# A change to a kernel

A Trainium2 kernel in raw Bass. Each change is traced through the code before it is run; then its result is given, and at the end why.

## The inputs

The reference program's inputs, by name, type and shape:

~~~text
x: float32 [16, 128, 256]
ctx_512: float32 [16, 128, 64]
L0_attn_w_qkv: float32 [768, 256]
L0_attn_wo: float32 [256, 256]
L0_attn_lambda_q1: float32 [16]
L0_attn_lambda_q2: float32 [16]
L0_attn_lambda_k1: float32 [16]
L0_attn_lambda_k2: float32 [16]
L0_attn_gamma: float32 [256]
L0_attn_beta: float32 [256]
L0_ffn_w_router: float32 [8, 256]
L0_ffn_wg: float32 [8, 640, 256]
L0_ffn_wu: float32 [8, 640, 256]
L0_ffn_wd: float32 [8, 256, 640]
L0_ffn_sg: float32 [2, 640, 256]
L0_ffn_su: float32 [2, 640, 256]
L0_ffn_sd: float32 [2, 256, 640]
~~~

## The kernel

This version passes the check below. Parts that the changes do not touch are left out, as marked.

~~~python
from contextlib import ExitStack
import concourse.bass as bass
from concourse import mybir
F32 = mybir.dt.float32
F16 = mybir.dt.float16
ALU = mybir.AluOpType
ACT = mybir.ActivationFunctionType
AX = mybir.AxisListType
P = 128
B, S, E = 16, 128, 256
T = B * S
EC = E // P
HEADS = 16
KV, GRP = 8, 4
SUB, SD = 32, 8
CTX = KV * SD
SLOTS = 32
USED = 3 * SD
NC, NI = SUB // 4, 4
FILLS = 8
WSCALE = 256.0
INIT_LAMBDA = 0.8
LN_EPS = 1e-5
NE, NSH, TOPK, I = 8, 2, 2, 640
NX = NE + NSH
IC = I // P
PW = EC * I
HALVES = ((0, 3), (3, 5))
G = 4
NG, GT = B // G, G * P
STEPS = NSH * IC
# ... lines 32 to 38 stand in the diff
         ("am", 1, 1), ("am", 1, 2), ("am", 1, 3), ("am", 1, 4), ("am", 1, 5), ("am", 1, 6), ("am", 1, 7),
         ("cm", 3, 0), ("cm", 3, 1))),
    (2, (("ae", 2, 0), ("ae", 2, 1), ("ae", 2, 2), ("ae", 2, 3), ("ae", 2, 4), ("ae", 2, 5), ("ae", 2, 6),
         ("ae", 2, 7), ("ce", 4, 0), ("ce", 4, 1), ("ce", 4, 2), ("ce", 4, 3), ("ce", 4, 4), ("ce", 4, 5),
         ("ce", 4, 6), ("ce", 4, 7))),
    (1, (("aqT", 1, 0), ("akT", 1, 0), ("v", 1, 0), ("xT", 0, 0), ("qk", 0, 0), ("are", 1, 0))),
    (1, (("rt", 7, 0), ("cre", 4, 0), ("x2T", 6, 0), ("ckT", 3, 0), ("cqT", 3, 0))),
    (1, (("apv0", 2, 0), ("abk0", 2, 0), ("cpv0", 4, 0), ("cbk0", 4, 0))),
    (1, (("yT", 3, 0), ("cbk1", 5, 0), ("out", 3, 0), ("apv1", 2, 0), ("abk1", 2, 0), ("gm", 2, 0), ("cpv1", 4, 0))),
)
ITERATIONS = B + 7
class Steps:
    def __init__(self, sem, n, b, k=0):
        self.sem, self.n, self.b, self.k = sem, n, b, k
    def mark(self, ins):
        self.k += 1
        assert self.k <= self.n
        ins.then_inc(self.sem, 1)
    def wait(self, eng):
        eng.wait_ge(self.sem, self.b * self.n + self.k)
class Turns:
    def __init__(self, rings, readers):
        self.readers, self.at, self.last = readers, {}, {}
        for size, names in rings:
            order = [(x, n - s, f) for n in range(ITERATIONS) for x, s, f in names if 0 <= n - s < B]
            for i, key in enumerate(order):
                self.at[key] = i
                self.last[key] = order[i - size] if i >= size else None
    def place(self, name, b, f=0):
        return self.at[name, b, f]
    def wait(self, pe, name, b, f=0):
        key = self.last[name, b, f]
        if key:
            sem, per = self.readers[key[0]]
            pe.wait_ge(sem, per * key[1] + (key[2] + 1 if per == FILLS else per))
class Attention:
    pass
def build(nc, a, out):
    ctx = ExitStack()
    sems = ExitStack()
    with sems, ctx:
        def sb(name, shape, dt=F32):
            return ctx.enter_context(nc.sbuf_tensor(name, shape, dt))
        def sem(name):
            return sems.enter_context(nc.semaphore(name))
# ... lines 84 to 86 left out
        wsh = sb("wsh", [P, NSH, 3, 2, PW], F16)
        xin = sb("xin", [P, XR, RW])
        lg = sb("lg", [P, B, NE])
        id16, id32 = sb("id16", [P, P], F16), sb("id32", [P, P])
        mhalf, eps = sb("mhalf", [P, 1]), sb("eps", [P, 1])
        ps = ctx.enter_context(nc.psum_tensor("ps", [P, 8, 512], F32))
# ... lines 93 to 96 left out
        wq_hi, wq_lo = sb("wq_hi", [P, EC, 3 * E], F16), sb("wq_lo", [P, EC, 3 * E], F16)
        wo_hi, wo_lo = sb("wo_hi", [P, EC, E], F16), sb("wo_lo", [P, EC, E], F16)
        wr_hi, wr_lo = sb("wr_hi", [P, EC, NE], F16), sb("wr_lo", [P, EC, NE], F16)
        wr_st = sb("wr_st", [P, EC, NE])
        cos, sin = sb("cos", [P, HEADS]), sb("sin", [P, HEADS])
        mask4 = sb("mask4", [P, P], F16)
# ... lines 103 to 106 left out
        def attention_tiles(p, vheads):
            t = Attention()
            t.qs, t.ks = sb(p + "qs", [P, SUB, SLOTS], F16), sb(p + "ks", [P, SUB, SLOTS], F16)
            t.qm, t.qt, t.kt = (sb(p + n, [P, NC, P], F16) for n in ("qm", "qt", "kt"))
# ... lines 111 to 117 left out
            t.m = ps[:, 6:8, :]
# ... lines 119 to 131 left out
        a_one, c_one, a_out = ps[:, 4, :], ps[:, 5, :], ps[:, 7, :]
        A.xt_hi, A.xt_lo = sb("a_xt_hi", [P, EC, P], F16), sb("a_xt_lo", [P, EC, P], F16)
        A.yt_hi, A.yt_lo = sb("a_yt_hi", [P, EC, P], F16), sb("a_yt_lo", [P, EC, P], F16)
# ... lines 135 to 139 left out
        A.x2t_hi, A.x2t_lo = sb("a_x2t_hi", [P, EC, P], F16), sb("a_x2t_lo", [P, EC, P], F16)
# ... lines 141 to 161 left out
        def load_piece(sp, row, k):
            sp.dma_start(wst[:, k % 2, :], a["wx"][bass.ds(row, 1)].rearrange("o p n -> (o p) n")
                         ).then_inc(s_wst[k % 2], 16)
        def split_high(act, m, k, dst):
            act.wait_ge(s_wst[k % 2], 16 * (m + k // 2) + 16)
            act.activation(dst, wst[:, k % 2, :], ACT.Copy, scale=WSCALE).then_inc(s_xwhi, 1)
        def split_low(dve, m, k, dst, hi, half=None):
            if half != 1:
                dve.wait_ge(s_xwhi, m + 1)
            c = slice(0, PW) if half is None else slice(half * PW // 2, (half + 1) * PW // 2)
            ins = dve.scalar_tensor_tensor(out=dst[:, c], in0=wst[:, k % 2, c], scalar=WSCALE, in1=hi[:, c],
                                           op0=ALU.mult, op1=ALU.subtract)
            if half != 0:
                ins.then_inc(s_xwlo, 1)
# ... lines 176 to 185 left out
        def score_bank(t, kind, b, f):
            name = ("a" if t is A else "c") + kind
            return ps[:, (0 if kind == "m" else 2) + turns.place(name, b, f) % 2, :]
# ... lines 189 to 191 left out
        def _(sp):
            xv = a["x"].rearrange("(b p) c -> p b c", p=P)
            sp.dma_start(x_all[:, 0:1, :], xv[:, 0:1, :]).then_inc(s_x[0], 16)
            sp.dma_start(id32[:], a["id32"]).then_inc(s_id, 16)
            sp.dma_start(wq_st, a["wqkvT"].rearrange("(c p) n -> p c n", p=P)).then_inc(s_wq, 16)
            for dst, src in ((id16, "id16"), (cos, "cos"), (sin, "sin"), (mask4, "mask4"),
                             (grp8, "grp8"), (gam, "gamma"), (bet, "beta")):
                sp.dma_start(dst[:], a[src]).then_inc(s_const, 16)
            sp.dma_start(lam_in[:], a["lams"].rearrange("p (k n) -> p k n", k=4)).then_inc(s_const, 16)
            sp.dma_start(mhalf[:], a["mhalf"]).then_inc(s_const, 16)
            sp.dma_start(x_all[:, 1:4, :], xv[:, 1:4, :]).then_inc(s_x[1], 16)
            sp.dma_start(wo_st, a["woT"].rearrange("(c p) n -> p c n", p=P)).then_inc(s_w, 16)
            sp.dma_start(wr_st[:], a["wrT"].rearrange("(c p) n -> p c n", p=P)).then_inc(s_w, 16)
            sp.dma_start(ctx_all[:], a["ctx"].rearrange("(b p) c -> p b c", p=P)).then_inc(s_ctx, 16)
            sp.dma_start(x_all[:, 4:B, :], xv[:, 4:B, :]).then_inc(s_x[2], 16)
            sp.wait_ge(s_set, 4)
            for k in range(2):
                load_piece(sp, NE * 3 + k, k)
            sp.wait_ge(s_pset, 11)
            sp.dma_start(zero[:, E:E + 1], a["pad_row"]).then_inc(s_rowno, 16)
            sp.dma_start(x_row[:, :, E], a["acc_row"], allow_slow_non_contiguous=True).then_inc(s_rowno, 16)
            for k in range(2, NSH * 3):
                sp.wait_ge(s_xwlo, k - 1)
                load_piece(sp, NE * 3 + k, k)
            sp.wait_ge(s_rowno, 32)
            sp.dma_start(xs.rearrange("(n p) c -> p n c", p=P),
                         zero[:].unsqueeze(1).to_broadcast([P, TILES, RW])).then_inc(s_zero, 16)
            sp.wait_ge(s_zero, 16)
# ... lines 220 to 336 left out
        def _(act):
            act.wait_ge(s_wq, 16)
            act.activation(wq_hi[:], wq_st, ACT.Copy, scale=WSCALE).then_inc(s_whi, 1)
            def setup():
                act.wait_ge(s_w, 32)
                for hi, st in ((wo_hi, wo_st), (wr_hi, wr_st[:])):
                    act.activation(hi[:], st, ACT.Copy, scale=WSCALE).then_inc(s_whi, 1)
# ... lines 344 to 347 left out
            def x_high(b):
                act.wait_ge(A.s_xT, b + 1)
                act.activation(A.xt_hi[:], a_one[:, 0:E].rearrange("p (c n) -> p c n", c=EC),
                               ACT.Copy).then_inc(A.s_xhi, 1)
            def v_in(b):
                act.wait_ge(A.s_vp, b + 1)
                act.activation(A.v[:, :, 0:16], a_one[:, 0:E].rearrange("p (h d) -> p h d", d=16),
                               ACT.Copy, scale=1.0 / WSCALE).then_inc(A.s_vin, 1)
            def q_high(b):
# ... lines 357 to 359 left out
                act.activation(A.qs[:, :, 0:4 * SD].rearrange("p j (r two d) -> p j r two d", r=2, d=SD)[:, :, :, 0, :],
                               A.rq[:, 0:E].rearrange("p (j d) -> p j d", d=SD).unsqueeze(2)
                               .to_broadcast([P, SUB, 2, SD]), ACT.Copy).then_inc(A.s_qhi, 1)
            def k_high(b):
                act.activation(A.ks[:, :, 0:2 * SD].rearrange("p j (r d) -> p j r d", d=SD),
                               A.rq[:, E:2 * E].rearrange("p (j d) -> p j d", d=SD).unsqueeze(2)
                               .to_broadcast([P, SUB, 2, SD]), ACT.Copy).then_inc(A.s_khi, 1)
            def cross_q_high(b):
# ... lines 368 to 370 left out
                act.activation(C.qs[:, :, 0:4 * SD].rearrange("p j (r two d) -> p j r two d", r=2, d=SD)[:, :, :, 0, :],
                               x_all[:, b, :].rearrange("p (j d) -> p j d", d=SD).unsqueeze(2)
                               .to_broadcast([P, SUB, 2, SD]), ACT.Copy).then_inc(C.s_qhi, 1)
            def cross_k_high(b):
# ... lines 375 to 378 left out
                for r in range(2):
                    act.activation(C.ks[:].rearrange("p (g r) s -> p g r s", r=GRP)[:, :, :, r * SD:(r + 1) * SD],
                                   ctx_all[:, b, :].rearrange("p (g d) -> p g d", d=SD).unsqueeze(2)
                                   .to_broadcast([P, KV, GRP, SD]), ACT.Copy).then_inc(C.s_khi, 1)
            def qm_in(t, one, b):
                act.wait_ge(t.s_qT, b + 1)
                act.activation(t.qm[:].rearrange("p c n -> p (c n)"), one.bitcast(F16), ACT.Copy
                               ).then_inc(t.s_qm_in, 1)
            def kt_in(t, one, b):
# ... lines 388 to 390 left out
                act.activation(t.kt[:].rearrange("p c n -> p (c n)"), one.bitcast(F16), ACT.Copy
                               ).then_inc(t.s_kt_in, 1)
            def reqt_in(t, one, b):
                act.wait_ge(t.s_reT, b + 1)
                act.activation(t.qt[:].rearrange("p c n -> p (c n)"), one.bitcast(F16), ACT.Copy
# ... lines 396 to 400 left out
            def ot_in(t, b, k):
                act.wait_ge(t.s_pv, 2 * b + k + 1)
                act.activation(t.ot[:, k, :], t.m[:, k, :], ACT.Copy).then_inc(t.s_ot[k], 1)
            def y_high(b):
                act.wait_ge(A.s_ynT, b + 1)
                act.activation(A.yt_hi[:], a_out[:, 0:E].rearrange("p (c n) -> p c n", c=EC),
                               ACT.Copy).then_inc(A.s_yhi, 1)
            def x2_high(b):
                act.wait_ge(A.s_x2T, b + 1)
                act.activation(A.x2t_hi[:], c_one[:, 0:E].rearrange("p (c n) -> p c n", c=EC),
                               ACT.Copy).then_inc(A.s_x2hi, 1)
# ... lines 412 to 474 left out
        def _(dve):
# ... lines 476 to 515 left out
            def qm_in(t, one, b):
                dve.wait_ge(t.s_qT, b + 1)
                dve.tensor_copy(t.qm[:].rearrange("p c n -> p (c n)"), one.bitcast(F16)).then_inc(t.s_qm_in, 1)
            def kt_in(t, one, b):
# ... lines 520 to 522 left out
                dve.tensor_copy(t.kt[:].rearrange("p c n -> p (c n)"), one.bitcast(F16)).then_inc(t.s_kt_in, 1)
            def reqt_in(t, one, b):
                dve.wait_ge(t.s_reT, b + 1)
                dve.tensor_copy(t.qt[:].rearrange("p c n -> p (c n)"), one.bitcast(F16)).then_inc(t.s_reqt, 1)
# ... lines 527 to 676 left out
        def _(pe):
            pe.wait_ge(s_id, 16)
            def x_T(b):
# ... lines 680 to 682 left out
                for c in range(EC):
                    ins = pe.transpose(a_one[:, c * P:(c + 1) * P], x_all[:, b, c * P:(c + 1) * P], id32[:])
                ins.then_inc(A.s_xT, 1)
            def split_matmul(o, l_hi, l_lo, r_hi, r_lo, chunks):
                n = 0
                for c in range(chunks):
                    for l, r in ((l_hi, r_hi), (l_hi, r_lo), (l_lo, r_hi)):
                        ins = pe.matmul(o, l(c), r(c), start=(n == 0), stop=(n == 3 * chunks - 1))
                        n += 1
                return ins
# ... lines 693 to 704 left out
            def stack_T(src, one, s):
                s16 = src[:].rearrange("p (c i) s -> p c (i s)", i=NI)
                d16 = one.bitcast(F16)
                for c in range(NC):
                    ins = pe.transpose(d16[:, c * P:(c + 1) * P], s16[:, c, :], id16[:])
                ins.then_inc(s, 1)
# ... lines 711 to 724 left out
            def max_scores(t, b, f):
# ... lines 726 to 730 left out
                for j in range(NI):
                    c = NI * (f // 4) + j
                    ins = pe.matmul(score_bank(t, "m", b, f)[:, j * P:(j + 1) * P], t.qm[r, c, :], t.kt[r, c, :],
                                    start=True, stop=True)
                ins.then_inc(t.s_maxfill, 1)
            def exp_scores(t, b, f):
# ... lines 737 to 740 left out
                if t is A:
                    pe.matmul(o.rearrange("p (j n) -> p j n", j=NI), id16[:],
# ... lines 743 to 745 left out
                for j in range(NI):
                    c = NI * (f // 4) + j
                    ins = pe.matmul(o[:, j * P:(j + 1) * P], t.kt[r, c, :], t.qt[r, c, :],
                                    start=t is C, stop=True, skip_group_check=t is A)
                ins.then_inc(t.s_expfill, 1)
            def values_self(b, k):
# ... lines 752 to 755 left out
                for a_ in range(2):
                    for g in range(4):
                        r = 4 * a_ + g
                        i0, j = 2 * (r % 2), r // 2
                        ins = pe.matmul(
# ... lines 761 to 764 left out
                ins.then_inc(A.s_pv, 1)
            def values_cross(b, k):
# ... lines 767 to 770 left out
                for g in range(4):
                    ins = pe.matmul(
                        C.m[32 * g:32 * g + 32, k, :].rearrange("p (i n) -> p i n", i=4),
                        C.v[:, 4 * k + g, :], C.pt[:, 4 * k:4 * k + 4, g, :], start=True, stop=True)
                ins.then_inc(C.s_pv, 1)
            def back_T(t, b, k):
                pe.wait_ge(t.s_ot[k], b + 1)
                turns.wait(pe, ("abk" if t is A else "cbk") + str(k), b)
                for j in range(4):
                    ins = pe.transpose(t.m[:, k, j * P:(j + 1) * P], t.ot[:, k, j * P:(j + 1) * P], id32[:])
                ins.then_inc(t.s_backT, 1)
# ... lines 782 to 785 left out
            def y_T(b):
                pe.wait_ge(A.s_yn, 2 * b + 2)
                turns.wait(pe, "yT", b)
                for c in range(EC):
                    ins = pe.transpose(a_out[:, c * P:(c + 1) * P], A.yn[:, c * P:(c + 1) * P], id32[:])
                ins.then_inc(A.s_ynT, 1)
# ... lines 792 to 798 left out
            def x2_T(b):
                pe.wait_ge(x2_ready, b + 1)
                turns.wait(pe, "x2T", b)
                for c in range(EC):
                    ins = pe.transpose(c_one[:, c * P:(c + 1) * P], x_all[:, b, c * P:(c + 1) * P], id32[:])
                ins.then_inc(A.s_x2T, 1)
# ... lines 805 to 886 left out
                if live(n - 3):
                    stack_k(C, c_one, n - 3)
                if live(n - 4):
                    exp_scores(C, n - 4, 6)
                    exp_scores(C, n - 4, 7)
                if live(n - 1):
                    max_scores(A, n - 1, 7)
                if live(n):
                    project_qk(n)
                if live(n - 3):
                    stack_q(C, c_one, n - 3)
                if live(n - 2):
                    group_mean(n - 2)
                if live(n - 1):
                    restack(A, a_one, n - 1)
                if live(n - 4):
                    values_cross(n - 4, 1)
                if live(n - 3):
                    max_scores(C, n - 3, 0)
                    max_scores(C, n - 3, 1)
                if live(n - 4):
                    back_T(C, n - 4, 0)
            for n in range(ITERATIONS):
                body(n)
        attention.close()
        ctx.close()
        ctx = top
        experts(nc, a, out, ctx, sems, ps, x_all, x_row, wst, wsh, lg, id16, id32, xin, xs, acc,
                s_xwlo, load_piece, split_high, split_low)
def experts(nc, a, out, ctx, sems, ps, x_all, x_row, wst, wsh, lg, id16, id32, xin, xs, acc,
            s_xwlo, load_piece, split_high, split_low):
    def sb(name, shape, dt=F32):
        return ctx.enter_context(nc.sbuf_tensor(name, shape, dt))
    def sem(name):
        return sems.enter_context(nc.semaphore(name))
# ... lines 922 to 939 stand in the diff
    den, wgt = sb("den", [P, B]), [sb("wgt0", [P, B]), sb("wgt1", [P, B])]
    hits = sb("hits", [P, NE, B], F16)
    incl, slot = (early[1][:, k * BE:(k + 1) * BE].rearrange("p (e b) -> p e b", b=B) for k in (1, 2))
    te, off, end = sb("te", [P, NE]), sb("off", [P, NE]), sb("end", [P, NE])
    cmp1 = early[1][:, 3 * BE:3 * BE + NE * T // P].rearrange("p (e t) -> p e t", e=NE)
    cmp2 = early[0][:, 0:NE * NE].rearrange("p (e f) -> p e f", e=NE)
    cmp3 = early[0][:, NE * NE:NE * NE + TILES * NE].rearrange("p (t e) -> p t e", e=NE)
    slf = sb("slf", [P, B])
    sl = [sb("sl0", [P, B], U32), sb("sl1", [P, B], U32)]
    tef, tei = sb("tef", [P, TILES]), sb("tei", [P, TILES], I32)
    bn, mv = sb("e_bn", [P, B, 6]), sb("e_mv", [P, B, 2])
    BL = B // LOADS
    ve, rs, mr, mh = sb("e_ve", [P, BL]), sb("e_rs", [P, B]), sb("e_mr", [P, B]), sb("e_mh", [P, BL])
# ... lines 953 to 959 stand in the diff
    f_const, f_dve, f_nought = sem("f_const"), sem("f_dve"), sem("f_nought")
    f_neg, f_exp, f_hits, f_rank, f_slots, f_tiles = (
        sem("f_neg"), sem("f_exp"), sem("f_hits"), sem("f_rank"), sem("f_slots"), sem("f_tiles"))
    f_scat = [sem(f"f_scat{g}") for g in range(NG)]
    f_wcol, f_wgt, f_init = sem("f_wcol"), sem("f_wgt"), sem("f_init")
    f_gT, f_ghi, f_glo = sem("f_gT"), sem("f_ghi"), sem("f_glo")
    f_xin = [sem(f"f_xin{k}") for k in range(XR)]
    f_xT, f_xhi, f_xlo = sem("f_xT"), sem("f_xhi"), sem("f_xlo")
# ... lines 968 to 974 stand in the diff
    c_mh, c_var, c_ve, c_rs, c_mr, c_nmr, c_n, c_out = (sem("w_" + n_) for n_ in (
        "mh", "var", "ve", "rs", "mr", "nmr", "n", "out"))
    c_ld = [sem(f"w_ld{k}") for k in range(LOADS)]
    N_CONST = 7
    HR = STEPS * NG
    PPG = NE * 3 // NG
    first_piece = lambda g: STEPS - PPG if g == 0 else 0
    def routed_tiles(eng, unit):
        for k in range(TILES):
            unit(k, 0, 0, k)
    with nc.Block() as block:
        @block.sync
        def _(sp):
            for dst, src in ((rev, "rev"), (reset, "reset"), (tile_rows, "tile_rows"), (before, "before"),
                             (tile_no, "tile_no"), (above, "above"), (ones, "ones")):
                sp.dma_start(dst[:], a[src]).then_inc(f_const, 16)
            xsv = xs.rearrange("(n p) c -> n p c", p=P)
            rows = acc[P:P + T, :].rearrange("(b p) c -> p b c", p=P)
            def piece(q, s):
                sp.wait_ge(s_xwlo, NSH * 3 + q - 1)
                load_piece(sp, q, s)
            def first_sum(g):
                sp.wait_ge(f_gy, 2 * g + 2)
                sp.dma_start(rows[:, G * g:G * g + G, :], x_all[:, G * g:G * g + G, :]).then_inc(f_init, 16)
            for g in range(NG):
                for s in range(PPG):
                    piece(PPG * g + s, s)
                if g:
                    first_sum(g - 1)
            def load_tile(n):
                if n < XR:
                    if n == 0:
                        for g in range(NG):
                            sp.wait_ge(f_scat[g], 16 * TOPK * G)
                else:
                    sp.wait_ge(f_acc, 16 * (n - XR + 1))
                sp.dma_start(xin[:, n % XR, :], xsv[n]).then_inc(f_xin[n % XR], 16)
# ... lines 1012 to 1019 stand in the diff
            for k in range(LOADS):
                sp.wait_ge(c_n, BL * (k + 1))
                sp.dma_start(out[k * BL * P:(k + 1) * BL * P, :].rearrange("(b p) c -> p b c", p=P),
                             x_all[:, BL * k:BL * k + BL, :]).then_inc(c_out, 16)
            sp.wait_ge(c_out, 16 * LOADS)
        @block.gpsimd
        def _(pool):
            pool.memset(nought[:], 0.0).then_inc(f_nought, 1)
            pool.memset(mh[:], -0.5).then_inc(c_mh, 1)
            pool.wait_ge(f_wgt, TOPK)
            pool.wait_ge(f_slots, TOPK)
            def scatter(g, k, nth):
                bs = slice(G * g, G * g + G)
                if k:
                    pool.wait_ge(f_scat[g], 16 * G)
                pool.tensor_copy(x_row[:, bs, E + 1], wgt[k][:, bs]).then_inc(f_wcol, 1)
                pool.wait_ge(f_wcol, nth + 1)
                for b in range(G * g, G * g + G):
                    pool.indirect_dma_start(xs, bass.IndirectOffsetOnAxis(ap=sl[k][:, b:b + 1], axis=0),
                                            x_row[:, b, :], None).then_inc(f_scat[g], 16)
            for nth, (g, k) in enumerate(((0, 0), (1, 0), (0, 1), (2, 0), (1, 1), (3, 0), (2, 1), (3, 1))):
                scatter(g, k, nth)
            def add_tile(n):
                pool.wait_ge(f_y, n + 1)
                if n:
                    pool.wait_ge(f_acc, 16 * n)
                else:
                    pool.wait_ge(f_init, 16 * NG)
                row = xin[:, n % XR, E:E + 1].bitcast(U32)
                pool.indirect_dma_start(acc, bass.IndirectOffsetOnAxis(ap=row, axis=0), y_sb[:, n % 2, :], None,
                                        compute_op=ALU.add).then_inc(f_acc, 16)
            for n in range(TILES):
                add_tile(n)
            def power(k):
                pool.wait_ge(c_var, BL * (k + 1))
# ... lines 1055 to 1067 left out
        def _(act):
            act.wait_ge(f_neg, 1)
            act.activation(sg[:], sg[:], ACT.Exp, scale=-1.0).then_inc(f_exp, 1)
            def group_high(g):
                act.wait_ge(f_gT, g + 1)
                for c in range(EC):
                    act.activation(xg_hi[:, c, :], xgp[:, c, :], ACT.Copy).then_inc(f_ghi, 1)
            def tanh(h, k, n):
                act.wait_ge(f_up, h + 1)
                if not isinstance(h, int) or h >= 2:
                    act.wait_ge(f_hlo, h - 1)
                act.activation(th[:, k % 2, 0:n], gate[:, k % 2, 0:n], ACT.Tanh, scale=0.5 / WSCALE
                               ).then_inc(f_th, 1)
            def hidden_high(h, k, dst):
                act.wait_ge(f_hid, h + 1)
                act.activation(dst, th[:, k % 2, 0:dst.shape[-1]], ACT.Copy).then_inc(f_hhi, 1)
            def group(g):
                for s in range(STEPS):
                    h = STEPS * g + s
                    tanh(h, s, GT)
                    k = s - first_piece(g)
                    if 0 <= k < PPG:
                        split_high(act, NSH * 3 // 2 + PPG // 2 * g, k, wr[:, PPG * g + k, 0, :])
                    if s == STEPS - 1 and g < NG - 1:
                        group_high(g + 1)
                    hidden_high(h, s, ht_hi[:, s % 2, 0:GT])
            def norm(k):
                act.wait_ge(c_nmr, k + 1)
                for b in range(k * BL, (k + 1) * BL):
                    act.activation(x_all[:, b, :], x_all[:, b, :], ACT.Identity, bias=mr[:, b:b + 1],
                                   scale=rs[:, b:b + 1]).then_inc(c_n, 1)
            def y_out(n):
                act.wait_ge(f_down, n + 1)
                if n >= 2:
                    act.wait_ge(f_acc, 16 * (n - 1))
                act.activation(y_sb[:, n % 2, :], yr, ACT.Copy, scale=xin[:, n % XR, E + 1:E + 2]).then_inc(f_y, 1)
            def x_high(n, k):
                act.wait_ge(f_xT, n + 1)
                act.activation(xr_hi[:, k % 2, :, :].rearrange("p c n -> p (c n)"), xrp,
                               ACT.Copy).then_inc(f_xhi, 1)
            group_high(0)
            for g in range(NG):
                group(g)
            def unit(n, i, m, k):
                for half in range(2):
                    c0, c1 = HALVES[half]
# ... lines 1114 to 1127 stand in the diff
        @block.vector
        def _(dve):
            steps = Steps(f_dve, 200, 0)
            st = lambda ins: (steps.mark(ins), steps.wait(dve))
            def over_b(v, n):
                return v.unsqueeze(2).to_broadcast([P, B, n])
            def over_e(v, n):
                return v.unsqueeze(1).to_broadcast([P, n, v.shape[1]])
            def scores():
                dve.wait_ge(f_exp, 1)
                dve.wait_ge(f_const, 16 * N_CONST)
                st(dve.tensor_scalar(sg[:], sg[:], 1.0, None, ALU.add))
                st(dve.reciprocal(sg[:], sg[:]))
            def choose(k):
                st(dve.tensor_reduce(top[k][:], sg[:], AX.X, ALU.max))
                st(dve.tensor_tensor(key[:], sg[:], over_b(top[k][:], NE), ALU.is_ge))
                st(dve.tensor_tensor(key[:], key[:], over_e(rev[:], B), ALU.mult))
                st(dve.tensor_reduce(kmax[:], key[:], AX.X, ALU.max))
                st(dve.tensor_tensor(oh[k][:], key[:], over_b(kmax[:], NE), ALU.is_equal))
                if k == 0:
                    st(dve.scalar_tensor_tensor(out=sg[:], in0=oh[k][:], scalar=-2.0, in1=sg[:],
                                                op0=ALU.mult, op1=ALU.add))
                else:
                    dve.tensor_tensor(hits[:].rearrange("p e b -> p b e"), oh[0][:], oh[1][:],
                                      ALU.add).then_inc(f_hits, 1)
            def weights_of_choices():
                st(dve.tensor_tensor(den[:], top[0][:], top[1][:], ALU.add))
                st(dve.reciprocal(den[:], den[:]))
                for k in range(TOPK):
                    dve.scalar_tensor_tensor(out=wgt[k][:], in0=top[k][:], scalar=1.0 / WSCALE, in1=den[:],
                                             op0=ALU.mult, op1=ALU.mult).then_inc(f_wgt, 1)
            def ranks():
                dve.wait_ge(f_rank, 1)
                flat = lambda v: v.rearrange("p e b -> p (e b)")
                st(dve.tensor_tensor_scan(flat(incl), reset[:], total, 0.0, ALU.mult, ALU.add))
                st(dve.tensor_tensor(flat(slot), flat(incl), total, ALU.subtract))
# ... lines 1164 to 1179 left out
            def tile_experts():
                st(dve.tensor_tensor(cmp3[:], tile_no[:].unsqueeze(2).to_broadcast([P, TILES, NE]),
                                     over_e(end[:], TILES), ALU.is_ge))
# ... lines 1183 to 1185 left out
            def group_low(g):
                for c in range(EC):
                    dve.wait_ge(f_ghi, EC * g + c + 1)
                    dve.tensor_tensor(xg_lo[:, c, :], xgp[:, c, :], xg_hi[:, c, :], ALU.subtract
# ... lines 1190 to 1198 left out
            def hidden_low(h, k, dst, hi):
                dve.wait_ge(f_hhi, h + 1)
                dve.tensor_tensor(dst, th[:, k % 2, 0:dst.shape[-1]], hi, ALU.subtract).then_inc(f_hlo, 1)
# ... lines 1202 to 1205 left out
            def add_group(g):
                dve.wait_ge(f_gdown, g + 1)
                dve.wait_ge(f_scat[g], 16 * TOPK * G)
                for t in range(2):
                    xa = x_all[:, G * g + 2 * t:G * g + 2 * t + 2, :]
                    dve.scalar_tensor_tensor(out=xa, in0=ps[:, 4 + t, :].rearrange("p (b c) -> p b c", c=E),
                                             scalar=1.0 / WSCALE, in1=xa, op0=ALU.mult, op1=ALU.add
                                             ).then_inc(f_gy, 1)
            def piece_low(g, s, half):
                k = s - first_piece(g)
                if 0 <= k < PPG:
                    w = wr[:, PPG * g + k, :, :]
                    split_low(dve, NSH * 3 + PPG * g + k, k, w[:, 1, :], w[:, 0, :], half)
            def group(g, extra=None):
                for s in range(STEPS):
                    h = STEPS * g + s
                    swiglu(h, s, GT)
                    if s == STEPS - 1 and g < NG - 1:
                        group_low(g + 1)
                    piece_low(g, s, 0)
                    hidden_low(h, s, ht_lo[:, s % 2, 0:GT], ht_hi[:, s % 2, 0:GT])
                    if s == 0 and g:
                        add_group(g - 1)
                    piece_low(g, s, 1)
                    if extra:
                        extra(s)
            def routing(s):
                if s == 0:
                    scores()
                    choose(0)
                elif s == 1:
                    choose(1)
                elif s == 2:
                    weights_of_choices()
                elif s == 4:
                    ranks()
                elif s == 5:
                    offsets()
                elif s == 6:
                    slots()
                elif s == 7:
                    tile_experts()
            dve.tensor_scalar(sg[:], lg[:], -87.0, None, ALU.max).then_inc(f_neg, 1)
            group_low(0)
            group(0, extra=routing)
            for g in range(1, NG):
                group(g)
            def x_low(n, k):
                dve.wait_ge(f_xhi, n + 1)
# ... lines 1255 to 1268 stand in the diff
                    h = HR + 2 * n + half
# ... lines 1270 to 1279 stand in the diff
        def _(pe):
            def group_T(g):
                for t in range(G):
                    for c in range(EC):
                        ins = pe.transpose(xgp[:, c, t * P:(t + 1) * P], x_all[:, G * g + t, c * P:(c + 1) * P],
                                           id32[:])
                ins.then_inc(f_gT, 1)
            def split_products(o, ls, rs_, first=True, last=True):
                n, m = 0, 3 * len(ls)
                for l, r in zip(ls, rs_):
                    for x, y in ((0, 0), (0, 1), (1, 0)):
                        ins = pe.matmul(o, l[x], r[y], start=(first and n == 0), stop=(last and n == m - 1),
                                        skip_group_check=not (first and last))
                        n += 1
                return ins
            def group_up(g, h, s):
                e, j = s // IC, s % IC
                if not isinstance(h, int) or h >= 2:
                    pe.wait_ge(f_hid, h - 1)
                for dst, m in ((gate, 0), (up, 1)):
                    for c in range(EC):
                        if s == 0 and m == 0:
                            pe.wait_ge(f_glo, EC * g + c + 1)
                        at = slice(c * I + j * P, c * I + (j + 1) * P)
                        ins = split_products(dst[:, s % 2, :], [(wsh[:, e, m, 0, at], wsh[:, e, m, 1, at])],
                                             [(xg_hi[:, c, :], xg_lo[:, c, :])], c == 0, c == EC - 1)
                ins.then_inc(f_up, 1)
            def group_down(h, s):
                e, j, p = s // IC, s % IC, s % 2
                if s == 0:
                    for k in range(G // 2):
                        pe.matmul(ps[:, 4 + k, :].rearrange("p (j n) -> p j n", n=P), nought[:],
                                  nought[:].unsqueeze(1).to_broadcast([P, 512 // P, P]),
                                  start=True, stop=False, skip_group_check=True)
                pe.wait_ge(f_hlo, h + 1)
                for t in range(G):
                    r = slice(t * P, (t + 1) * P)
                    ins = split_products(yp[:, t, :], [(ht_hi[:, p, r], ht_lo[:, p, r])],
                                         [(wsh[:, e, 2, 0, j * E:(j + 1) * E], wsh[:, e, 2, 1, j * E:(j + 1) * E])],
                                         first=False, last=(s == STEPS - 1))
                if s == STEPS - 1:
                    ins.then_inc(f_gdown, 1)
            def group(g, rank_at=None):
                for s in range(STEPS):
                    h = STEPS * g + s
                    group_up(g, h, s)
                    if s == rank_at:
                        pe.wait_ge(f_const, 16 * N_CONST)
                        pe.wait_ge(f_hits, 1)
                        hf = hits[:].rearrange("p e b -> p (e b)")
                        pe.matmul(rank, above[:], hf, start=True, stop=True)
                        pe.matmul(total, ones[:], hf, start=True, stop=True).then_inc(f_rank, 1)
                    if s == 1 and g:
                        pe.wait_ge(f_gy, 2 * g)
                    if s:
                        group_down(h - 1, s - 1)
                    elif g:
                        group_down(h - 1, STEPS - 1)
                    if s == STEPS - 3 and g < NG - 1:
                        group_T(g + 1)
            def x_T(n):
                pe.wait_ge(f_xin[n % XR], 16 * (n // XR + 1))
                for c in range(EC):
                    ins = pe.transpose(xrp[:, c * P:(c + 1) * P], xin[:, n % XR, c * P:(c + 1) * P], id32[:])
                ins.then_inc(f_xT, 1)
            def tile_up(n, k, half, w):
                pe.wait_ge(f_hid, HR + 2 * n + half - 1)
                c0, c1 = HALVES[half]
                for dst, m in ((gate, 0), (up, 1)):
                    ins = split_products(
                        dst[:, half, 0:(c1 - c0) * P],
                        [(xr_hi[:, k % 2, c, :], xr_lo[:, k % 2, c, :]) for c in range(EC)],
# ... lines 1352 to 1371 stand in the diff
                return lambda m, r, lo, w_: wr[:, bass.ds(e + m, 1), r, lo:lo + w_].rearrange("p o n -> p (o n)")
            group_T(0)
            pe.wait_ge(f_nought, 1)
            for g in range(NG):
                group(g, rank_at=None if g else 3)
            pe.wait_ge(s_xwlo, 3 * NX)
# ... lines 1378 to 1403 stand in the diff
    inv = (1.0 / np.float32(10000.0) ** (np.arange(0, hd, 2, dtype=np.float32) / np.float32(hd))).astype(np.float32)
    ang = np.arange(S, dtype=np.float32)[:, None] * inv[None, :]
    ang = np.concatenate([ang, ang], axis=-1)
    sign = np.where(np.arange(hd) < hd // 2, -1.0, 1.0).astype(np.float32)
    n = np.arange(P)
    return {
        "cos": (np.cos(ang) / np.float32(WSCALE)).astype(np.float32),
        "sin": (np.sin(ang) * sign / np.float32(WSCALE)).astype(np.float32),
        "mask4": np.where(n[:, None] > n[None, :], 4.0, 0.0).astype(np.float16),
        "id16": np.eye(P, dtype=np.float16),
        "id32": np.eye(P, dtype=np.float32),
        "grp8": np.where(n[:, None] // 8 == n[None, :] // 8, 0.125, 0.0).astype(np.float32),
        "mhalf": np.full((P, 1), -0.5, np.float32),
        **{k: np.ascontiguousarray(np.broadcast_to(v, (P,) + v.shape)) for k, v in {
            "rev": np.arange(NE, 0, -1).astype(np.float32),
            "reset": np.tile(np.where(np.arange(B) == 0, 0.0, 1.0), NE).astype(np.float32),
            "tile_rows": (np.arange(T // P) * P).astype(np.float32),
            "before": (np.arange(NE)[None, :] < np.arange(NE)[:, None]).astype(np.float32),
            "tile_no": np.arange(TILES).astype(np.float32),
        }.items()},
        "above": (n[:, None] < n[None, :]).astype(np.float16),
        "ones": np.ones((P, P), np.float16),
        "pad_row": n.astype(np.uint32).reshape(P, 1).view(np.float32),
        "acc_row": (P + np.arange(T, dtype=np.uint32).reshape(B, P).T).copy().view(np.float32),
    }
def kernel(**inputs):
    import numpy as np
    import concourse.bacc as bacc
    from concourse.bass_utils import run_bass_kernel_spmd
    g = lambda n: np.asarray(inputs[n])
    arrays = {
        "x": g("x").reshape(T, E),
        "ctx": g("ctx_512").reshape(T, CTX),
        "wqkvT": np.ascontiguousarray(g("L0_attn_w_qkv").T),
        "woT": np.ascontiguousarray(g("L0_attn_wo").T),
        "wrT": np.ascontiguousarray(g("L0_ffn_w_router").T),
# ... lines 1440 to 1455 left out
~~~

## The check

Each version is built for the chip and then run in the instruction-level simulator with its race detector on. The run must end, and the outputs must be finite and agree with the reference within bounds. A version can fail by a data race, a semaphore race, a deadlock, NaN or inf, wrong values, a read of memory that it has not written, or a refusal by the build. The simulator fills memory that was never written with NaN and refuses most reads of bytes that still belong to an earlier tile.

## Change 1, to the kernel above

~~~diff
--- before.py
+++ after.py
@@ -32,7 +32,7 @@
 TILES = T * TOPK // P + NE - 1
 ROWS = TILES * P
 RW = E + 2
-XR = 4
+XR = 6
 LOADS = 8
 RINGS = (
     (2, (("cm", 4, 2), ("cm", 4, 3), ("cm", 4, 4), ("cm", 4, 5), ("cm", 4, 6), ("cm", 4, 7), ("am", 1, 0),
@@ -922,18 +922,21 @@
     U32, I32 = mybir.dt.uint32, mybir.dt.int32
     BE = B * NE
     wr = sb("wr", [P, NE * 3, 2, PW], F16)
-    xg_hi, xg_lo = sb("xg_hi", [P, EC, GT], F16), sb("xg_lo", [P, EC, GT], F16)
-    xr_hi, xr_lo = sb("xr_hi", [P, 2, EC, P], F16), sb("xr_lo", [P, 2, EC, P], F16)
+    xt_h = sb("xt_h", [P, 4 * I], F16)
+    xg_hi, xg_lo = (xt_h[:, k * EC * GT:(k + 1) * EC * GT].rearrange("p (c n) -> p c n", c=EC) for k in range(2))
+    ht = xt_h[:].rearrange("p (k r j n) -> p k r j n", k=2, r=2, j=IC)
+    xr = sb("xr", [P, 2, 2, EC, P], F16)
+    xr_hi, xr_lo = xr[:, 0], xr[:, 1]
     th = sb("th", [P, 2, GT])
-    ht_hi, ht_lo = sb("ht_hi", [P, 2, GT], F16), sb("ht_lo", [P, 2, GT], F16)
-    hs = sb("hs", [P, 2, I], F16)
-    ht = sb("ht", [P, IC, 2, P], F16)
+    hid = sb("hid", [P, 4 * I], F16)
+    ht_hi, ht_lo = (hid[:, k * 2 * GT:(k + 1) * 2 * GT].rearrange("p (s n) -> p s n", s=2) for k in range(2))
+    hs = hid[:].rearrange("p (k r c) -> p k r c", k=2, r=2)
     y_sb = sb("y_sb", [P, 2, E])
     rev, reset, tile_rows = sb("rev", [P, NE]), sb("reset", [P, BE]), sb("tile_rows", [P, T // P])
     before, tile_no = sb("before", [P, NE, NE]), sb("tile_no", [P, TILES])
     nought = sb("nought", [P, P], F16)
     above, ones = sb("above", [P, P], F16), sb("ones", [P, P], F16)
-    early = [y_sb[:].rearrange("p k c -> p (k c)"), hs[:].bitcast(F32).rearrange("p k c -> p (k c)")]
+    early = [y_sb[:].rearrange("p k c -> p (k c)"), xr[:].rearrange("p r k c n -> p (r k c n)").bitcast(F32)]
     sg, key = sb("sg", [P, B, NE]), early[1][:, 0:BE].rearrange("p (b e) -> p b e", e=NE)
     oh = [sb("oh0", [P, B, NE]), sb("oh1", [P, B, NE])]
     top, kmax = [sb("top0", [P, B]), sb("top1", [P, B])], sb("kmax", [P, B])
@@ -953,7 +956,6 @@
     gate, up = ps[:, 0:2, :], ps[:, 2:4, :]
     yp = ps[:, 4:6, :].rearrange("p k (t c) -> p (k t) c", c=E)
     yr = ps[:, 4, 0:E]
-    htp = [ps[:, 5 + 2 * k, :].bitcast(F16)[:, 0:(c1 - c0) * 2 * P] for k, (c0, c1) in enumerate(HALVES)]
     xgp = ps[:, 6:8, :]
     xrp = ps[:, 6, 0:E]
     rank, total = ps[:, 7, 0:BE], ps[:, 7, 256:256 + BE]
@@ -968,7 +970,7 @@
     f_up = sem("f_up")
     f_th, f_act, f_hid = sem("f_th"), sem("f_act"), sem("f_hid")
     f_hhi, f_hlo = sem("f_hhi"), sem("f_hlo")
-    f_hT, f_hTin = sem("f_hT"), [sem("f_hTin0"), sem("f_hTin1")]
+    f_hT = sem("f_hT")
     f_gdown, f_gy = sem("f_gdown"), sem("f_gy")
     f_down, f_y = sem("f_down"), sem("f_y")
     f_acc = sem("f_acc")
@@ -1012,8 +1014,14 @@
             for n in range(XR):
                 load_tile(n)
             first_sum(NG - 1)
-            for n in range(XR, TILES):
-                load_tile(n)
+            for n in range(TILES):
+                sp.wait_ge(f_hlo, HR + 2 * n + 2)
+                if n >= 2:
+                    sp.wait_ge(f_down, n - 1)
+                sp.dma_start_transpose(out=ht[:, n % 2].rearrange("p r j n -> p (r j) n"),
+                                       in_=hs[:, n % 2].rearrange("p r c -> p (r c)")).then_inc(f_hT, 16)
+                if n + XR - 2 >= XR and n + XR - 2 < TILES:
+                    load_tile(n + XR - 2)
             sp.wait_ge(f_acc, 16 * TILES)
             for k in range(LOADS):
                 sp.dma_start(x_all[:, BL * k:BL * k + BL, :], rows[:, BL * k:BL * k + BL, :]).then_inc(c_ld[k], 16)
@@ -1114,14 +1122,14 @@
                     tanh(HR + 2 * n + half, half, (c1 - c0) * P)
                     if half == 0 and k < TILES - 1:
                         x_high(n + 1, k + 1)
-                    hidden_high(HR + 2 * n + half, half, hs[:, 0, c0 * P:c1 * P])
-                if n:
-                    y_out(n - 1)
-                act.wait_ge(f_hT, 2 * n + 1)
-                act.activation(ht[:, 0:HALVES[0][1], :, :].rearrange("p j r n -> p (j r n)"), htp[0],
-                               ACT.Copy).then_inc(f_hTin[0], 1)
+                    if half == 0 and n >= 2:
+                        act.wait_ge(f_hT, 16 * (n - 1))
+                    hidden_high(HR + 2 * n + half, half, hs[:, n % 2, 0, c0 * P:c1 * P])
+                if n >= 2:
+                    y_out(n - 2)
             x_high(0, 0)
             routed_tiles(act, unit)
+            y_out(TILES - 2)
             y_out(TILES - 1)
             for k in range(LOADS):
                 norm(k)
@@ -1255,14 +1263,8 @@
                 dve.tensor_tensor(xr_lo[:, k % 2, :, :].rearrange("p c n -> p (c n)"), xrp,
                                   xr_hi[:, k % 2, :, :].rearrange("p c n -> p (c n)"), ALU.subtract
                                   ).then_inc(f_xlo, 1)
-            def second_half_in(n):
-                dve.wait_ge(f_hT, 2 * n + 2)
-                dve.tensor_copy(ht[:, HALVES[1][0]:, :, :].rearrange("p j r n -> p (j r n)"), htp[1]
-                                ).then_inc(f_hTin[1], 1)
             def unit(n, i, m, k):
-                if m or k:
-                    second_half_in(n - 1)
-                else:
+                if n == 0:
                     add_group(NG - 1)
                 for half in range(2):
                     c0, c1 = HALVES[half]
@@ -1270,10 +1272,9 @@
                     swiglu(h, half, (c1 - c0) * P)
                     if half == 0 and k < TILES - 1:
                         x_low(n + 1, k + 1)
-                    hidden_low(h, half, hs[:, 1, c0 * P:c1 * P], hs[:, 0, c0 * P:c1 * P])
+                    hidden_low(h, half, hs[:, n % 2, 1, c0 * P:c1 * P], hs[:, n % 2, 0, c0 * P:c1 * P])
             x_low(0, 0)
             routed_tiles(dve, unit)
-            second_half_in(TILES - 1)
             for b in range(B):
                 spread(b)
         @block.tensor
@@ -1352,20 +1353,11 @@
                         [(w(m, 0, c * I + c0 * P, (c1 - c0) * P), w(m, 1, c * I + c0 * P, (c1 - c0) * P))
                          for c in range(EC)])
                 ins.then_inc(f_up, 1)
-            def h_T(n, half):
-                pe.wait_ge(f_hlo, HR + 2 * n + half + 1)
-                c0, c1 = HALVES[half]
-                for j in range(c0, c1):
-                    for r in range(2):
-                        o = (2 * (j - c0) + r) * P
-                        ins = pe.transpose(htp[half][:, o:o + P], hs[:, r, j * P:(j + 1) * P], id16[:])
-                ins.then_inc(f_hT, 1)
             def down(n, w):
-                for half in range(2):
-                    pe.wait_ge(f_hTin[half], n + 1)
-                if not isinstance(n, int) or n:
+                pe.wait_ge(f_hT, 16 * (n + 1))
+                if n:
                     pe.wait_ge(f_y, n)
-                split_products(yr, [(ht[:, j, 0, :], ht[:, j, 1, :]) for j in range(IC)],
+                split_products(yr, [(ht[:, n % 2, 0, j, :], ht[:, n % 2, 1, j, :]) for j in range(IC)],
                                [(w(2, 0, j * E, E), w(2, 1, j * E, E)) for j in range(IC)]).then_inc(f_down, 1)
             def weights_of(n):
                 e = pe.value_load(tei[0:1, bass.ds(n, 1)], min_val=0, max_val=3 * (NE - 1))
@@ -1378,26 +1370,23 @@
             pe.wait_ge(f_tiles, 1)
             pe.wait_ge(f_glo, EC * NG)
             x_T(0)
-            w = weights_of(0)
+            w = [weights_of(0)]
             for n in range(TILES):
                 if n == 0:
                     group_down(HR - 1, STEPS - 1)
                 pe.wait_ge(f_xlo, n + 1)
-                tile_up(n, n, 0, w)
-                if n:
-                    h_T(n - 1, 1)
+                tile_up(n, n, 0, w[n])
                 if n < TILES - 1:
                     x_T(n + 1)
-                tile_up(n, n, 1, w)
-                w_next = weights_of(n + 1) if n < TILES - 1 else None
-                if n:
-                    down(n - 1, w_last)
-                else:
+                tile_up(n, n, 1, w[n])
+                if n == 1:
                     pe.wait_ge(f_gy, 2 * NG)
-                h_T(n, 0)
-                w_last, w = w, w_next
-            h_T(TILES - 1, 1)
-            down(TILES - 1, w_last)
+                if n >= 2:
+                    down(n - 2, w[n - 2])
+                if n < TILES - 1:
+                    w.append(weights_of(n + 1))
+            down(TILES - 2, w[TILES - 2])
+            down(TILES - 1, w[TILES - 1])
 def constants():
     import numpy as np
     hd = E // HEADS
~~~

### Trace

1. The diff, in order.
   - `XR` 4→6: `xin` slots, `f_xin` list, `load_tile` waits.
   - Tiles: `xg_hi/xg_lo` and `ht` share `xt_h`; `ht_hi/ht_lo` and `hs` share `hid`; `xr_hi/xr_lo` become halves of `xr`; `early[1]` moves from `hs` to `xr`.
   - `htp` (banks 5 and 7) is removed; `f_hTin` is removed; `f_hT` stays, one semaphore.
   - SP: per tile a `dma_start_transpose` from `hs[n%2]` to `ht[n%2]`, with loads interleaved.
   - ACT: waits on `f_hT`, `hs` indexed by `n % 2`, `y_out` lags by two.
   - DVE: `second_half_in` is removed, `hs` indexed by `n % 2`.
   - PE: `h_T` is removed, `down` waits on `f_hT` and lags by two, `w` is a list.

2. Space and shapes. `xt_h` holds 2560 F16. The `xg` views take 2·2·512 = 2048 of them, and `ht` takes 2·2·5·128 = 2560. `hid` holds 2560: `ht_hi/ht_lo` take 2·1024, `hs` takes 2·2·640. The old tiles were 4096+2048+4096+2560+2560 = 15360 bytes per partition, the new ones 5120+2048+5120 = 12288. `xin` grows 2·258·4 = 2064, so the net falls by 1008. Space closes.

3. Does `early[1]` still fit? `xr` is 1024 F16, or 512 fp32 words. The farthest use is `cmp1`, from 3·128 = 384 to 384+8·16 = 512. It ends exactly on the edge. The first `xr` writer is `x_high(0, 0)`, behind `f_xT`, which PE raises after `pe.wait_ge(f_tiles, 1)`. The increment of `f_tiles` lies in omitted lines, but routing on DVE ends with `tile_experts` and marks its steps on `early[1]` with `st`. No fault shows.

4. Can the first transpose overwrite `xg` while it is read? Transpose 0 waits `f_hlo >= HR + 2`. That needs tile 0's `f_up`, issued on PE after the last `group_up`. The Trainium skill (TensorE) says matmuls start and complete in program order, so all `xg` reads are finished. Closed.

5. Can `hs` writes hit live `ht_hi/ht_lo`? The last shared step has s = 9, p = 1, so `group_down(HR - 1, STEPS - 1)` reads hid[512:1024] and hid[1536:2048]. It is issued before `tile_up(0, 0, 0, w[0])`. ACT's `hidden_high(HR)` depends through `f_hid` and `f_th` on that `tile_up`'s `f_up`. Ordered. DVE's last `hidden_low` comes before it through `pe.wait_ge(f_hlo, h + 1)` in `group_down`.

6. Transposed layout: in is [128, 1280], out is [128, 10, 128], 2-byte, partitions a multiple of 16, issued from SP, destination SBUF. With index k = r·5+j, `ht[p, r, j, n]` should hold `hs[n, r, j*128+p]`, and `down` reads `ht[:, n % 2, 0, j, :]` as the stationary operand with contraction on p. The layout agrees. The source is written by ACT (r = 0) and DVE (r = 1), both before `f_hlo` HR+2n+2. These are the only printed crossbar transposes, all on one stream.

7. PSUM. Bank 4 holds `yr` and part of `yp`. `down(0)` comes at n = 2, after PE waited `f_gy >= 2*NG` at n = 1, so `add_group(3)` has read it. `down(n)` for n > 0 waits `f_y >= n`, so `y_out(n-1)` has read it. Bank 6: `x_T(n+1)` follows `f_xlo >= n+1`. Closed.

8. Deadlock? TILES = 32+7 = 39. SP at n = 2 waits `f_hlo` HR+6 and `f_down` 1, issues transpose 2, then `load_tile(6)` waits `f_acc` 16. PE at n = 2 issues `tile_up(2)`, `x_T(3)` (slot 3 is preloaded), then `down(0)`, needing transpose 0. ACT's unit 2 reaches `y_out(0)` after both hidden halves. `add_tile(0)` needs `f_init` 64, from `first_sum(3)`, issued before the transposes. Middle, n = 20: `load_tile(24)` waits `f_acc` 16·19, tile 18, whose `y_out(18)` is in unit 20. PE needs slot of tile 21, loaded at SP n = 17. Last: n = 34 loads tile 38; the tail does `down(37)`, `down(38)`, then `y_out(37)`, `y_out(38)`. No cycle.

9. `xin` reuse: tile n+4 lands in slot (n-2)%6 after `f_acc >= 16*(n-1)`, which covers add of tile n-2, after its `y_out`. `f_xin` is one semaphore per slot. Closed. `w[n-2]` is still held when `down(n-2)` needs it.

10. Now `f_hT`. Every transpose does `.then_inc(f_hT, 16)`. The waiters are PE, `pe.wait_ge(f_hT, 16 * (n + 1))`, and ACT, `act.wait_ge(f_hT, 16 * (n - 1))`. Question: can transpose n+1 be in flight before transpose n is known complete? SP never waits on `f_hT`. For transposes 0 and 1 it waits only `f_hlo` HR+2 and HR+4. HR+4 comes from tile 1's hidden halves, which need `tile_up(1)` on PE. PE's first wait on `f_hT` is in `down(0)`, at n = 2, after both halves of `tile_up(2)`. ACT's first is in unit 2, `f_hT >= 16`, also after tile 1. So nothing holds transpose 1 until transpose 0 lands.

11. General trip, n = 10 and 11. Transpose 11 waits `f_hlo` HR+24 and `f_down` 10, hence `down(9)`, hence `f_hT >= 160`, transposes 0 to 9. ACT in unit 11 waits `f_hT >= 160` as well. `load_tile(14)` between them waits `f_acc` 144, tile 8. None covers transpose 10. Two transposes share the semaphore in flight on every trip.

12. Does queue order help? The Trainium skill (DMA) says completion is not FIFO per issuing engine, and that two in-flight DMAs sharing one semaphore let a wait for 16·(k+1) pass on the later DMA's engine increments before the earlier has landed. `down(0)`'s wait for 16 can thus be met by increments of transpose 1, and so can ACT's wait for 16 before overwriting `hs[0]`. Other streamed loads here avoid this: `s_wst[k % 2]`, `f_xin[n % XR]`, and `add_tile` waits `16 * n` before its next DMA. The old code had PE transposes increment `f_hT` by 1 in program order, so the single name was safe there.

13. Weighing. Space, aliasing, banks and slot reuse close, and no deadlock appears. The one open fault is `f_hT`: transposes n and n+1 are unordered and both increment it, so the wait can be met by the wrong increments. The reads of `ht` and the overwrite of `hs` depend on the same wait, but the ambiguity is in the semaphore and would be reported there, first at the wait for 16. The remaining doubt is whether the checker treats one queue's transposes as ordered. The forecast is a semaphore race.

Verdict before the run: it fails with a semaphore race (chance of passing: 17 in 100).

### Result

The version failed with a semaphore race.

~~~text
SemaphoreRace: SP (I-8865) increments semaphore 232:f_hT from 16 to 32 and is not ordered after PE (I-20979)'s wait for it >= 16, which can be met by SP (I-8863) (incremented it to 16) and also by this update: on hardware the wait may pass after either.
~~~

## Why change 1 failed

Another version passed the same check. Against the failing version:

~~~diff
--- before.py
+++ after.py
@@ -970,7 +970,7 @@
     f_up = sem("f_up")
     f_th, f_act, f_hid = sem("f_th"), sem("f_act"), sem("f_hid")
     f_hhi, f_hlo = sem("f_hhi"), sem("f_hlo")
-    f_hT = sem("f_hT")
+    f_hT = [sem("f_hT0"), sem("f_hT1")]
     f_gdown, f_gy = sem("f_gdown"), sem("f_gy")
     f_down, f_y = sem("f_down"), sem("f_y")
     f_acc = sem("f_acc")
@@ -1019,7 +1019,7 @@
                 if n >= 2:
                     sp.wait_ge(f_down, n - 1)
                 sp.dma_start_transpose(out=ht[:, n % 2].rearrange("p r j n -> p (r j) n"),
-                                       in_=hs[:, n % 2].rearrange("p r c -> p (r c)")).then_inc(f_hT, 16)
+                                       in_=hs[:, n % 2].rearrange("p r c -> p (r c)")).then_inc(f_hT[n % 2], 16)
                 if n + XR - 2 >= XR and n + XR - 2 < TILES:
                     load_tile(n + XR - 2)
             sp.wait_ge(f_acc, 16 * TILES)
@@ -1123,7 +1123,7 @@
                     if half == 0 and k < TILES - 1:
                         x_high(n + 1, k + 1)
                     if half == 0 and n >= 2:
-                        act.wait_ge(f_hT, 16 * (n - 1))
+                        act.wait_ge(f_hT[n % 2], 16 * (n // 2))
                     hidden_high(HR + 2 * n + half, half, hs[:, n % 2, 0, c0 * P:c1 * P])
                 if n >= 2:
                     y_out(n - 2)
@@ -1354,7 +1354,7 @@
                          for c in range(EC)])
                 ins.then_inc(f_up, 1)
             def down(n, w):
-                pe.wait_ge(f_hT, 16 * (n + 1))
+                pe.wait_ge(f_hT[n % 2], 16 * (n // 2 + 1))
                 if n:
                     pe.wait_ge(f_y, n)
                 split_products(yr, [(ht[:, n % 2, 0, j, :], ht[:, n % 2, 1, j, :]) for j in range(IC)],
~~~

Every tile's `dma_start_transpose` ends in `.then_inc(f_hT, 16)` on one semaphore. SP never waits on `f_hT`: transpose 0 is gated by `sp.wait_ge(f_hlo, HR + 2 * n + 2)` alone, and so is transpose 1, because `if n >= 2` skips the `f_down` wait. PE's first wait, `pe.wait_ge(f_hT, 16 * (n + 1))` with n = 0, asks for 16. I-8863 takes the count from 0 to 16 and I-8865 from 16 to 32, and nothing orders I-8865 after that wait or after the increment by I-8863 that it counts. The message states the rule: a wait must not be one that another, unordered update can also meet.

The repair makes `f_hT` two semaphores. PE waits for `16 * (n // 2 + 1)` on `f_hT[n % 2]`, ACT for `16 * (n // 2)`. The next increment of the same semaphore is transpose n+2, which waits `sp.wait_ge(f_down, n - 1)`, in its own numbering, so `down(n)` has finished; its `f_hlo` wait also follows ACT's wait in unit n+2. This is a cure.

A chip can be harmed: the Trainium skill (DMA) says two DMAs in flight on one semaphore let the wait pass before the earlier has landed, as the engines finish independently. `down(0)` could then read unfinished `ht`, or ACT overwrite `hs` early. No chip run is shown.

The trace in hindsight. The forecast was right. Steps 10 to 12 decided it: no `f_hT` wait on SP, and a wait for 16 that transpose 1 can help to meet. Step 9's slot reuse stands: n+4 minus `XR` plus 1 is n-1, so `f_acc >= 16*(n-1)` covers the add of tile n-2. Step 2's 15360, 12288 and 1008 recount correctly, as do TILES = 39 and step 8's tile 38 at n = 34. The order that step 8 gives for the tail is wrong: `down(38)` waits for `f_y >= 38`, so `y_out(37)` comes before it. Step 3 rested partly on left-out lines for `f_tiles`. The result settles step 13's doubt whether one queue's transposes count as ordered: their completion increments do not.

To carry over. When on-engine work that raised a semaphore in program order is replaced by DMAs, check whether two of them can be in flight on that semaphore before the wait for the first; here one semaphore per buffer slot, with slot reuse ordered behind the wait, was enough.
